# Set-up phase of the conditional-mix and MoE FFN kernel: transposed mixing weights, PSUM bank plan for the weight transposes, and load order

A Trainium2 kernel in raw Bass, reviewed for correctness before it was run.

## The reference

~~~python
import numpy as np
import jax
import jax.numpy as jnp
def _softmax(x, axis=-1):
    return jax.nn.softmax(x, axis=axis)
def _gelu(x):
    return jax.nn.gelu(x, approximate=True)
def _silu(x):
    return jax.nn.silu(x)
def _sigmoid(x):
    return jax.nn.sigmoid(x)
def _layernorm(x, axis=-1, eps=1e-05):
    m = jnp.mean(x, axis=axis, keepdims=True)
    v = jnp.var(x, axis=axis, keepdims=True)
    return (x - m) / jnp.sqrt(v + eps)
def _scatter_add(tgt, idx, src, axis=0):
    return tgt.at[idx].add(src)
def _segment_sum(src, seg, n):
    return jax.ops.segment_sum(src, seg, n)
kernel_name = 'mk_adaln_ffn_d1_seqx_r8_fa1f01'
def setup_inputs(seed: int=0):
    np.random.seed(seed)
    _w = jnp.asarray
    def _rec_inputs():
        import jax
        import jax.numpy as jnp
        _rk = jax.random.key(seed)
        x = -0.000125 + 0.9999 * jax.random.normal(jax.random.fold_in(_rk, 1), (128, 32, 512), jnp.float32)
        _lenS = 32 - jax.random.randint(jax.random.fold_in(_rk, 7), (128,), 0, max(1, 32 // 4) + 1, jnp.int32)
        _lenS2 = 32 - jax.random.randint(jax.random.fold_in(_rk, 8), (128,), 0, max(1, 32 // 4) + 1, jnp.int32)
        cond_128 = 0.0061147 + 1.02565 * jax.random.normal(jax.random.fold_in(_rk, 11), (128, 128), jnp.float32)
        return (x, cond_128)
    x, cond_128 = _rec_inputs()
    def _L0_cond_setup():
        import jax, jax.numpy as jnp
        import numpy as np
        K = 8
        T = 1.0
        D_EMBD = 128
        IN_C = 32
        OUT_C = 32
        BS = 32
        H = 512
        HID = 128
        key = jax.random.key(seed)
        ks = jax.random.split(key, 10)
        s = lambda fan_in: 1.0 / np.sqrt(fan_in)
        return {'x': jax.random.normal(ks[0], (BS, IN_C, H), dtype=jnp.float32), 'embedding': jax.random.normal(ks[1], (BS, D_EMBD), dtype=jnp.float32), 'W0': jax.random.normal(ks[2], (D_EMBD, HID), dtype=jnp.float32) * s(D_EMBD), 'b0': jnp.zeros((HID,), dtype=jnp.float32), 'W1': jax.random.normal(ks[3], (HID, HID), dtype=jnp.float32) * s(HID), 'b1': jnp.zeros((HID,), dtype=jnp.float32), 'W2': jax.random.normal(ks[4], (HID, K), dtype=jnp.float32) * s(HID), 'b2': jnp.zeros((K,), dtype=jnp.float32), 'weight': jax.random.normal(ks[5], (K, OUT_C, IN_C, 1), dtype=jnp.float32) * s(IN_C), 'bias_k': jax.random.normal(ks[6], (K, OUT_C), dtype=jnp.float32) * 0.1}
    _L0_cond_all = _L0_cond_setup()
    _L0_cond_in = {k: v for k, v in _L0_cond_all.items() if k in ('W0', 'b0', 'W1', 'b1', 'W2', 'b2', 'weight', 'bias_k')}
    del _L0_cond_all
    def _L0_ffn_setup():
        import jax, jax.numpy as jnp
        import numpy as np
        E = 8
        R = 8
        DIN = 512
        DOUT = 512
        TOP_K = 2
        SCALING = 2.0
        def _moe_lora(xf, gate_W, A, B):
            gate_probs = jax.nn.softmax(xf @ gate_W.T, axis=-1)
            weights, sel = jax.lax.top_k(gate_probs, TOP_K)
            weights = weights / jnp.sum(weights, axis=-1, keepdims=True)
            T = xf.shape[0]
            w_dense = jnp.zeros((T, E), xf.dtype).at[jnp.arange(T)[:, None], sel].add(weights)
            h = jnp.einsum('td,erd->ter', xf, A)
            h = h * (w_dense[:, :, None] * SCALING)
            return jnp.einsum('ter,eor->to', h, B)
        key = jax.random.key(seed)
        k0, k1, k2, k3, k4 = jax.random.split(key, 5)
        x = jax.random.normal(k0, (4, 256, DIN), jnp.float32)
        W_base = jax.random.normal(k1, (DOUT, DIN), jnp.float32) * 0.02
        gate_W = jax.random.normal(k2, (E, DIN), jnp.float32) * 0.02
        A = jax.random.normal(k3, (E, R, DIN), jnp.float32) * 0.02
        B = jax.random.normal(k4, (E, DOUT, R), jnp.float32) * 0.02
        return {'x': x, 'W_base': W_base, 'gate_W': gate_W, 'A': A, 'B': B}
    _L0_ffn_all = _L0_ffn_setup()
    _L0_ffn_in = {k: v for k, v in _L0_ffn_all.items() if k in ('W_base', 'gate_W', 'A', 'B')}
    del _L0_ffn_all
    return {'x': x, 'cond_128': cond_128, 'L0_cond_W0': _L0_cond_in['W0'], 'L0_cond_b0': _L0_cond_in['b0'], 'L0_cond_W1': _L0_cond_in['W1'], 'L0_cond_b1': _L0_cond_in['b1'], 'L0_cond_W2': _L0_cond_in['W2'], 'L0_cond_b2': _L0_cond_in['b2'], 'L0_cond_weight': _L0_cond_in['weight'], 'L0_cond_bias_k': _L0_cond_in['bias_k'], 'L0_ffn_W_base': _L0_ffn_in['W_base'], 'L0_ffn_gate_W': _L0_ffn_in['gate_W'], 'L0_ffn_A': _L0_ffn_in['A'], 'L0_ffn_B': _L0_ffn_in['B']}
def reference(x, cond_128, L0_cond_W0, L0_cond_b0, L0_cond_W1, L0_cond_b1, L0_cond_W2, L0_cond_b2, L0_cond_weight, L0_cond_bias_k, L0_ffn_W_base, L0_ffn_gate_W, L0_ffn_A, L0_ffn_B):
    import jax
    import jax.numpy as jnp
    def _L0_cond_ref(x, embedding, W0, b0, W1, b1, W2, b2, weight, bias_k):
        import jax, jax.numpy as jnp
        import numpy as np
        K = 8
        T = 1.0
        D_EMBD = 128
        IN_C = 32
        OUT_C = 32
        BS = 32
        H = 512
        HID = 128
        h = jax.nn.gelu(embedding @ W0 + b0, approximate=False)
        h = jax.nn.gelu(h @ W1 + b1, approximate=False)
        att = jax.nn.softmax((h @ W2 + b2) / T, axis=-1)
        agg_w = jnp.einsum('bk,koi->boi', att, weight[..., 0])
        agg_b = att @ bias_k
        out = jnp.einsum('boi,bih->boh', agg_w, x) + agg_b[:, :, None]
        return out
    def _L0_ffn_ref(x, W_base, gate_W, A, B):
        import jax, jax.numpy as jnp
        import numpy as np
        E = 8
        R = 8
        DIN = 512
        DOUT = 512
        TOP_K = 2
        SCALING = 2.0
        def _moe_lora(xf, gate_W, A, B):
            gate_probs = jax.nn.softmax(xf @ gate_W.T, axis=-1)
            weights, sel = jax.lax.top_k(gate_probs, TOP_K)
            weights = weights / jnp.sum(weights, axis=-1, keepdims=True)
            T = xf.shape[0]
            w_dense = jnp.zeros((T, E), xf.dtype).at[jnp.arange(T)[:, None], sel].add(weights)
            h = jnp.einsum('td,erd->ter', xf, A)
            h = h * (w_dense[:, :, None] * SCALING)
            return jnp.einsum('ter,eor->to', h, B)
        xf = x.reshape(-1, x.shape[-1])
        out = xf @ W_base.T + _moe_lora(xf, gate_W, A, B)
        return out.reshape(*x.shape[:-1], DOUT)
    x = x + _L0_ffn_ref(_L0_cond_ref(x, cond_128, L0_cond_W0, L0_cond_b0, L0_cond_W1, L0_cond_b1, L0_cond_W2, L0_cond_b2, L0_cond_weight, L0_cond_bias_k), L0_ffn_W_base, L0_ffn_gate_W, L0_ffn_A, L0_ffn_B)
    return x
_drawn_inputs = setup_inputs
def setup_inputs(seed=0):
    import zlib
    import numpy as np
    out = dict(_drawn_inputs(seed))
    spreads = {'L0_cond_b0': (0.0, 0.8), 'L0_cond_b1': (0.0, 0.662), 'L0_cond_b2': (0.0, 0.632)}
    factors = {'L0_cond_bias_k': 3.467, 'L0_ffn_gate_W': 4.795, 'L0_ffn_A': 4.135, 'L0_ffn_B': 4.178}
    for name, (base, spread) in spreads.items():
        noise = np.random.default_rng([zlib.crc32(name.encode()), seed]).standard_normal(out[name].shape)
        drawn = base * np.exp(spread * noise) if base else spread * noise
        out[name] = jnp.asarray(drawn.astype(out[name].dtype))
    for name, factor in factors.items():
        out[name] = (out[name] * factor).astype(out[name].dtype)
    return out
~~~

## The kernel before

This version passed the check below.

~~~python
import concourse.bass as bass
from concourse import mybir
from contextlib import ExitStack
def adaln_moe_ffn_kernel(nc, x, cond, w0, b0, w1, b1, w2, b2, mix_w, mix_b, w_base, gate_w, lora_a, lora_b, out):
    f32, f32r = mybir.dt.float32, mybir.dt.float32r
    ALU = mybir.AluOpType
    ACT = mybir.ActivationFunctionType
    AX = mybir.AxisListType
    P = 128
    BATCH, CH, D = x.shape
    K = mix_w.shape[0]
    E, R, _ = lora_a.shape
    ER = E * R
    GA = ER + E
    SPT = P // CH
    TILES = BATCH // SPT
    C = D // P
    SLOTS = 4
    GROUPS = TILES // SLOTS
    QUAD = 32
    PARTS = P // QUAD
    HALF = D // 2
    WIDE = D + GA
    LOW = -3.0e38
    OPB = P // CH
    BLOCKS = CH // OPB
    FIRST, OTHERS = slice(0, 2), slice(2, TILES)
    x_tiles = x.rearrange("(t s) c d -> t (s c) d", s=SPT)
    out_tiles = out.rearrange("(t s) c d -> t (s c) d", s=SPT)
    ctx = ExitStack()
    with ctx:
        def sb(name, shape, dt=f32):
            return ctx.enter_context(nc.sbuf_tensor(name, shape, dt))
        def sem(name):
            return ctx.enter_context(nc.semaphore(name))
        ident = sb("ident", [P, P])
        ones = sb("ones", [P, P])
        ones_r = sb("ones_r", [P, P], f32r)
        cond_sb = sb("cond_sb", [P, P])
        condT = sb("condT", [P, P])
        w0_sb = sb("w0_sb", [P, P])
        w1_sb = sb("w1_sb", [P, P])
        w2_sb = sb("w2_sb", [P, K])
        b0_col = sb("b0_col", [P, 1])
        b1_col = sb("b1_col", [P, 1])
        b2_row = sb("b2_row", [1, K])
        h1T = sb("h1T", [P, P])
        h2T = sb("h2T", [P, P])
        att_max = sb("att_max", [P, 1])
        att_neg = sb("att_neg", [P, 1])
        att_exp = sb("att_exp", [P, K])
        att_sum = sb("att_sum", [P, 1])
        att_inv = sb("att_inv", [P, 1])
        att = sb("att", [P, K])
        att_parts = sb("att_parts", [P, PARTS, QUAD])
        attT = sb("attT", [P, BATCH], f32r)
        mix_raw = sb("mix_raw", [P, CH + 1, CH])
        mix_parts = sb("mix_parts", [P, CH + 1, CH], f32r)
        agg_nat = sb("agg_nat", [P, CH + 1, CH])
        warm = sb("warm", [P, 1])
        agg_bd = sb("agg_bd", [P, TILES, SPT, CH])
        agg_b = sb("agg_b", [P, TILES])
        w_nat = sb("w_nat", [P, C, D])
        wT_hi = sb("wT_hi", [P, C, WIDE], f32r)
        wT_lo = sb("wT_lo", [P, C, WIDE], f32r)
        ga_nat = sb("ga_nat", [GA, D])
        b_nat = sb("b_nat", [P, C, ER])
        b_twice = sb("b_twice", [P, C, 2, ER])
        bT_hi = sb("bT_hi", [P, D], f32r)
        bT_lo = sb("bT_lo", [P, D], f32r)
        w_sum = sb("w_sum", [P, D])
        ga_sum = sb("ga_sum", [P, GA])
        x_sb = sb("x_sb", [P, SLOTS, D])
        xb = sb("xb", [P, SLOTS, D])
        xb_part = sb("xb_part", [P, 2, D])
        y_hi = sb("y_hi", [P, 2, C, P], f32r)
        y_lo = sb("y_lo", [P, 2, C, P], f32r)
        ga = sb("ga", [P, GA + 6])
        top8 = sb("top8", [P, 8])
        taken = sb("taken", [P, 8])
        rest = sb("rest", [P, E + 6])
        chosen = sb("chosen", [P, E])
        gap = sb("gap", [P, 2, E])
        gap_exp = sb("gap_exp", [P, 2, E])
        gate = sb("gate", [P, E])
        gate_total = sb("gate_total", [P, 1])
        gate_inv = sb("gate_inv", [P, 1])
        hs = sb("hs", [P, ER])
        hs_parts = sb("hs_parts", [P, 2, 2, ER])
        hsT = sb("hsT", [P, 2, P], f32r)
        o_sb = sb("o_sb", [P, SLOTS, D])
        ps = ctx.enter_context(nc.psum_tensor("ps", [P, 8, 512], f32))
        YT, HT, OA, OB = 0, 2, 4, 6
        ident_ready, ones_ready = sem("ident_ready"), sem("ones_ready")
        raw_zeroed, bd_zeroed, warm_ready = sem("raw_zeroed"), sem("bd_zeroed"), sem("warm_ready")
        fill_step = sem("fill_step")
        cond_in, w0_in, w1_in, w2_in = sem("cond_in"), sem("w0_in"), sem("w1_in"), sem("w2_in")
        mixb_in, b0_in, b1_in, b2_in = sem("mixb_in"), sem("b0_in"), sem("b1_in"), sem("b2_in")
        mix_in, ga_in, b_in = sem("mix_in"), sem("ga_in"), sem("b_in")
        w_in = [sem(f"w_in{a}") for a in range(C)]
        mix_hi_ready, mix_parted, mixb_ready = sem("mix_hi_ready"), sem("mix_parted"), sem("mixb_ready")
        condT_ps, condT_ready = sem("condT_ps"), sem("condT_ready")
        h_ps, h_ready = sem("h_ps"), sem("h_ready")
        logits_ps, att_step, att_exp_ready = sem("logits_ps"), sem("att_step"), sem("att_exp_ready")
        att_ready, attT_ps, attT_ready = sem("att_ready"), sem("attT_ps"), sem("attT_ready")
        wT_ps, w_hi_ready, w_lo_ready = sem("wT_ps"), sem("w_hi_ready"), sem("w_lo_ready")
        gaT_ps, ga_hi_ready, ga_lo_ready = sem("gaT_ps"), sem("ga_hi_ready"), sem("ga_lo_ready")
        b_copied, bT_ps, b_hi_ready, b_lo_ready = sem("b_copied"), sem("bT_ps"), sem("b_hi_ready"), sem("b_lo_ready")
        nat_ps, nat_by_act, nat_by_dve = sem("nat_ps"), sem("nat_by_act"), sem("nat_by_dve")
        aggT_ps, agg_by_act, agg_by_dve = sem("aggT_ps"), sem("agg_by_act"), sem("agg_by_dve")
        aggb_ps, aggb_ready = sem("aggb_ps"), sem("aggb_ready")
        wsum_ps, wsum_ready, gasum_ps, gasum_ready = sem("wsum_ps"), sem("wsum_ready"), sem("gasum_ps"), sem("gasum_ready")
        x_in = [sem(f"x_in{k}") for k in range(SLOTS)]
        stored = [sem(f"stored{k}") for k in range(SLOTS)]
        mixed = sem("mixed")
        yhi_ready, ylo_ready = sem("yhi_ready"), sem("ylo_ready")
        ga_done = sem("ga_done")
        gate_step = sem("gate_step")
        gap_ready, gap_exp_ready = sem("gap_ready"), sem("gap_exp_ready")
        hs_ready, hsT_ps, hsT_ready = sem("hs_ready"), sem("hsT_ps"), sem("hsT_ready")
        lora_done, half_ready, out_ready = sem("lora_done"), sem("half_ready"), sem("out_ready")
        xb_step, xb_ready = sem("xb_step"), sem("xb_ready")
        hs_step = sem("hs_step")
        LINKS = 8
        block = ctx.enter_context(nc.Block())
        @block.sync
        def _(sp):
            sp.dma_start(cond_sb[:], cond).then_inc(cond_in, 16)
            sp.dma_start(w0_sb[:], w0).then_inc(w0_in, 16)
            sp.dma_start(w1_sb[:], w1).then_inc(w1_in, 16)
            sp.dma_start(w2_sb[:], w2).then_inc(w2_in, 16)
            sp.wait_ge(raw_zeroed, 1)
            for q in range(PARTS):
                rows = slice(q * QUAD, q * QUAD + K)
                sp.dma_start(mix_raw[rows, 0:CH, :], mix_w.rearrange("k o i a -> k o (i a)")).then_inc(mix_in, 16)
            for a in range(C):
                sp.dma_start(w_nat[:, a], w_base[a * P:(a + 1) * P, :]).then_inc(w_in[a], 16)
            for q in range(PARTS):
                sp.dma_start(mix_raw[q * QUAD:q * QUAD + K, CH, :], mix_b).then_inc(mixb_in, 16)
            for a in range(C):
                sp.dma_start(b_nat[:, a].rearrange("p (e r) -> p e r", e=E),
                             lora_b.rearrange("e (a p) r -> a p e r", p=P)[a]).then_inc(b_in, 16)
            for k in range(SLOTS):
                sp.dma_start(x_sb[:, k], x_tiles[k]).then_inc(x_in[k], 16)
            def step(t, k, first, last, turn):
                if not first:
                    sp.wait_ge(out_ready, t)
                    sp.dma_start(out_tiles[t - 1], o_sb[:, (k - 1) % SLOTS]).then_inc(stored[(k - 1) % SLOTS], 16)
                if not turn:
                    sp.wait_ge(mixed, t + 1)
                    sp.wait_ge(xb_ready, t + 1)
                    sp.dma_start(x_sb[:, k], x_tiles[t + SLOTS]).then_inc(x_in[k], 16)
            for k in range(SLOTS):
                step(k, k, k == 0, False, False)
            with sp.Fori(1, GROUPS - 1) as g:
                for k in range(SLOTS):
                    step(g * SLOTS + k, k, False, False, False)
            for k in range(SLOTS):
                step((GROUPS - 1) * SLOTS + k, k, False, k == SLOTS - 1, True)
            sp.wait_ge(half_ready, TILES)
            sp.dma_start(out_tiles[TILES - 1][:, HALF:D], o_sb[:, SLOTS - 1, HALF:D]).then_inc(stored[SLOTS - 1], 16)
            sp.wait_ge(out_ready, TILES)
            sp.dma_start(out_tiles[TILES - 1][:, 0:HALF], o_sb[:, SLOTS - 1, 0:HALF]).then_inc(stored[SLOTS - 1], 16)
            for k in range(SLOTS - 1):
                sp.wait_ge(stored[k], 16 * GROUPS)
            sp.wait_ge(stored[SLOTS - 1], 16 * (GROUPS + 1))
        @block.gpsimd
        def _(pool):
            nc.gpsimd.memset(ident[:], 0.0).then_inc(fill_step, 1)
            pool.dma_start(b0_col[:], b0.rearrange("(p a) -> p a", a=1)).then_inc(b0_in, 16)
            pool.wait_ge(fill_step, 1)
            nc.gpsimd.affine_select(out=ident[:], in_=ident[:], compare_op=ALU.not_equal, fill=1.0, base=0,
                                    pattern=[[-1, P]], channel_multiplier=1).then_inc(ident_ready, 1)
            pool.dma_start(b1_col[:], b1.rearrange("(p a) -> p a", a=1)).then_inc(b1_in, 16)
            pool.dma_start(b2_row[:], b2.rearrange("(a k) -> a k", a=1)).then_inc(b2_in, 16)
            nc.gpsimd.memset(ones[:], 1.0).then_inc(ones_ready, 1)
            nc.gpsimd.memset(att_parts[:], 0.0).then_inc(ones_ready, 1)
            nc.gpsimd.memset(ones_r[:].bitcast(f32), 1.0).then_inc(ones_ready, 1)
            pool.dma_start(ga_nat[0:ER, :], lora_a.rearrange("e r d -> (e r) d")).then_inc(ga_in, 16)
            pool.dma_start(ga_nat[ER:GA, :], gate_w).then_inc(ga_in, 16)
            half = TILES // 2
            nc.gpsimd.memset(agg_bd[:, half:TILES], 0.0).then_inc(bd_zeroed, 1)
            pool.wait_ge(mixb_in, 16 * PARTS)
            nc.gpsimd.tensor_copy(mix_parts[:, CH], mix_raw[:, CH]).then_inc(fill_step, 1)
            pool.wait_ge(fill_step, 2)
            los = slice(P // 2, P)
            nc.gpsimd.tensor_tensor(mix_parts[los, CH], mix_raw[los, CH], mix_parts[los, CH].bitcast(f32),
                                    ALU.subtract).then_inc(mixb_ready, 1)
            pool.wait_ge(mixb_ready, 1)
            nc.gpsimd.memset(ga[:], LOW).then_inc(ones_ready, 1)
            nc.gpsimd.memset(taken[:], LOW).then_inc(ones_ready, 1)
            pool.wait_ge(b_in, 16 * C)
            nc.gpsimd.tensor_copy(b_twice[:, :, 0], b_nat[:]).then_inc(b_copied, 1)
            nc.gpsimd.tensor_copy(b_twice[:, :, 1], b_nat[:]).then_inc(b_copied, 1)
            pool.wait_ge(wsum_ready, 1)
            pool.wait_ge(aggb_ready, SPT)
            def step(t, k, turn, peeled):
                pool.wait_ge(x_in[k], 16 * turn + 16)
                nc.gpsimd.tensor_tensor(xb_part[:, k % 2], w_sum[:],
                                        agg_b[:, bass.ds(t, 1)].to_broadcast([P, D]), ALU.mult).then_inc(xb_step, 1)
                pool.wait_ge(xb_step, t + 1)
                if not peeled:
                    pool.wait_ge(out_ready, t - SLOTS + 1)
                nc.gpsimd.tensor_tensor(xb[:, k], xb_part[:, k % 2], x_sb[:, k], ALU.add).then_inc(xb_ready, 1)
            for k in range(SLOTS):
                step(k, k, 0, True)
            with pool.Fori(1, GROUPS) as g:
                for k in range(SLOTS):
                    step(g * SLOTS + k, k, g, False)
        def agg_pieces(o, tiles):
            for s in range(SPT):
                src = ps[o * CH:(o + 1) * CH, 4:6, :].rearrange("p a n -> p (a n)") \
                    .rearrange("p (j t s) -> p s t j", s=SPT, t=TILES)[:, s, tiles]
                dst = agg_bd[s * CH:(s + 1) * CH, :, s, :].rearrange("p t (j o) -> p o t j", o=OPB)[:, o, tiles]
                yield dst, src
        @block.scalar
        def _(act):
            act.wait_ge(warm_ready, 1)
            nc.scalar.activation(warm[:], warm[:], ACT.Gelu)
            def w_hi(a):
                act.wait_ge(wT_ps, a + 1)
                nc.scalar.activation(wT_hi[:, :, a * P:(a + 1) * P], ps[:, 2 + a % 2, :].rearrange("p (c n) -> p c n", c=C),
                                     ACT.Copy).then_inc(w_hi_ready, 1)
            act.wait_ge(h_ps, 1)
            act.wait_ge(b0_in, 16)
            nc.scalar.activation(h1T[:], ps[:, 0, P:2 * P], ACT.Gelu, bias=b0_col[:]).then_inc(h_ready, 1)
            act.wait_ge(h_ps, 2)
            act.wait_ge(b1_in, 16)
            nc.scalar.activation(h2T[:], ps[:, 0, 2 * P:3 * P], ACT.Gelu, bias=b1_col[:]).then_inc(h_ready, 1)
            act.wait_ge(att_step, 2)
            nc.scalar.activation(att_exp[:], ps[:, 0, 3 * P:3 * P + K], ACT.Exp, bias=att_neg[:],
                                 accum_out=att_sum[:]).then_inc(att_exp_ready, 1)
            w_hi(0)
            w_hi(1)
            act.wait_ge(nat_ps, 1)
            nc.scalar.copy(agg_nat[:, 0:CH // 2].rearrange("p o i -> p (o i)"), ps[:, 4, :]).then_inc(nat_by_act, 1)
            act.wait_ge(nat_ps, 3)
            nc.scalar.copy(agg_nat[:, CH], ps[:, 0, P:P + CH]).then_inc(nat_by_act, 1)
            act.wait_ge(gaT_ps, 1)
            nc.scalar.activation(wT_hi[:, :, D:WIDE], ps[:, 1, 0:C * GA].rearrange("p (c n) -> p c n", c=C),
                                 ACT.Copy).then_inc(ga_hi_ready, 1)
            act.wait_ge(bd_zeroed, 2)
            act.wait_ge(aggT_ps, 1)
            def spread(tiles):
                for o in (2, 3):
                    for dst, src in agg_pieces(o, tiles):
                        nc.scalar.copy(dst, src).then_inc(agg_by_act, 1)
            spread(FIRST)
            w_hi(2)
            w_hi(3)
            def yhi(t, k):
                act.wait_ge(mixed, t + 1)
                nc.scalar.activation(y_hi[:, k % 2], ps[:, YT + k % 2, :].rearrange("p (c n) -> p c n", c=C),
                                     ACT.Copy).then_inc(yhi_ready, 1)
            def copy_hsT(t, k):
                act.wait_ge(hsT_ps, t + 1)
                nc.scalar.activation(hsT[:, k % 2], ps[:, HT, 0:P], ACT.Copy, scale=2.0).then_inc(hsT_ready, 1)
            yhi(0, 0)
            act.wait_ge(aggb_ps, 1)
            for s in range(SPT):
                nc.scalar.copy(agg_b[s * CH:(s + 1) * CH, :], ps[0:CH, 7, 0:BATCH]
                                      .rearrange("p (t s) -> p s t", s=SPT)[:, s]).then_inc(aggb_ready, 1)
            spread(OTHERS)
            yhi(1, 1)
            act.wait_ge(bT_ps, 1)
            nc.scalar.activation(bT_hi[:], ps[:, 7, :], ACT.Copy).then_inc(b_hi_ready, 1)
            act.wait_ge(gasum_ps, 1)
            nc.scalar.activation(ga_sum[:], ps[:, 2, P:P + GA], ACT.Copy).then_inc(gasum_ready, 1)
            act.wait_ge(wsum_ps, 1)
            nc.scalar.activation(w_sum[:], ps[:, 3, :], ACT.Copy).then_inc(wsum_ready, 1)
            def step(t, k, first, last):
                if not first:
                    copy_hsT(t - 1, (k - 1) % SLOTS)
                act.wait_ge(gap_ready, t + 1)
                nc.scalar.activation(gap_exp[:, k % 2], gap[:, k % 2], ACT.Exp).then_inc(gap_exp_ready, 1)
                if not last:
                    yhi(t + 2, k)
            for k in range(SLOTS):
                step(k, k, k == 0, False)
            with act.Fori(1, GROUPS - 1) as g:
                for k in range(SLOTS):
                    step(g * SLOTS + k, k, False, False)
            for k in range(SLOTS):
                step((GROUPS - 1) * SLOTS + k, k, False, k >= SLOTS - 2)
            copy_hsT(TILES - 1, SLOTS - 1)
        @block.vector
        def _(dve):
            nc.vector.memset(warm[:], 0.0).then_inc(warm_ready, 1)
            nc.vector.memset(mix_raw[:], 0.0).then_inc(raw_zeroed, 1)
            half = TILES // 2
            nc.vector.memset(agg_bd[:, 0:half // 2], 0.0)
            dve.wait_ge(condT_ps, 1)
            nc.vector.tensor_copy(condT[:], ps[:, 0, 0:P]).then_inc(condT_ready, 1)
            nc.vector.memset(agg_bd[:, half // 2:half], 0.0).then_inc(bd_zeroed, 1)
            def w_lo(a):
                dve.wait_ge(w_hi_ready, a + 1)
                cols = slice(a * P, (a + 1) * P)
                nc.vector.tensor_tensor(wT_lo[:, :, cols], ps[:, 2 + a % 2, :].rearrange("p (c n) -> p c n", c=C),
                                        wT_hi[:, :, cols].bitcast(f32), ALU.subtract).then_inc(w_lo_ready, 1)
            dve.wait_ge(mix_in, 16 * PARTS)
            nc.vector.tensor_copy(mix_parts[:, 0:CH], mix_raw[:, 0:CH]).then_inc(mix_hi_ready, 1)
            dve.wait_ge(mix_hi_ready, 1)
            los, half = slice(P // 2, P), CH // 2
            nc.vector.tensor_tensor(mix_parts[los, 0:half], mix_raw[los, 0:half], mix_parts[los, 0:half].bitcast(f32),
                                    ALU.subtract).then_inc(mix_parted, 1)
            dve.wait_ge(logits_ps, 1)
            nc.vector.reduce_max(att_max[:], ps[:, 0, 3 * P:3 * P + K], AX.X).then_inc(att_step, 1)
            dve.wait_ge(att_step, 1)
            nc.vector.tensor_scalar(att_neg[:], att_max[:], -1.0, None, ALU.mult).then_inc(att_step, 1)
            nc.vector.tensor_tensor(mix_parts[los, half:CH], mix_raw[los, half:CH], mix_parts[los, half:CH].bitcast(f32),
                                    ALU.subtract).then_inc(mix_parted, 1)
            dve.wait_ge(att_exp_ready, 1)
            nc.vector.reciprocal(att_inv[:], att_sum[:]).then_inc(att_step, 1)
            dve.wait_ge(att_step, 3)
            nc.vector.tensor_scalar(att[:], att_exp[:], att_inv[:], None, ALU.mult).then_inc(att_step, 1)
            dve.wait_ge(att_step, 4)
            dve.wait_ge(ones_ready, 2)
            pairs = att_parts[:].rearrange("p (a h) n -> p a h n", h=2)
            twice = att[:].rearrange("p (a n) -> p a n", a=1).to_broadcast([P, 2, K])
            nc.vector.tensor_copy(pairs[:, :, 0, 0:K].bitcast(f32r), twice).then_inc(att_step, 1)
            dve.wait_ge(att_step, 5)
            nc.vector.tensor_tensor(pairs[:, :, 1, 0:K], twice, pairs[:, :, 0, 0:K], ALU.subtract).then_inc(att_ready, 1)
            dve.wait_ge(attT_ps, 1)
            nc.vector.tensor_copy(attT[:], ps[:, 0, 0:BATCH]).then_inc(attT_ready, 1)
            w_lo(0)
            dve.wait_ge(nat_ps, 2)
            nc.vector.tensor_copy(agg_nat[:, CH // 2:CH].rearrange("p o i -> p (o i)"), ps[:, 5, :]).then_inc(nat_by_dve, 1)
            w_lo(1)
            dve.wait_ge(ga_hi_ready, 1)
            nc.vector.tensor_tensor(wT_lo[:, :, D:WIDE], ps[:, 1, 0:C * GA].rearrange("p (c n) -> p c n", c=C),
                                    wT_hi[:, :, D:WIDE].bitcast(f32), ALU.subtract).then_inc(ga_lo_ready, 1)
            dve.wait_ge(bd_zeroed, 2)
            dve.wait_ge(aggT_ps, 1)
            def spread(tiles):
                for o in (0, 1):
                    for dst, src in agg_pieces(o, tiles):
                        nc.vector.tensor_copy(dst, src).then_inc(agg_by_dve, 1)
            spread(FIRST)
            w_lo(2)
            w_lo(3)
            def ylo(t, k):
                dve.wait_ge(yhi_ready, t + 1)
                nc.vector.tensor_tensor(y_lo[:, k % 2], ps[:, YT + k % 2, :].rearrange("p (c n) -> p c n", c=C),
                                        y_hi[:, k % 2].bitcast(f32), ALU.subtract).then_inc(ylo_ready, 1)
            def link(ins, t, n):
                ins.then_inc(gate_step, 1)
                dve.wait_ge(gate_step, LINKS * t + n)
            def choose(t, k):
                bank, gp = OB + k % 2, k % 2
                scalar = agg_b[:, bass.ds(t, 1)]
                dve.wait_ge(ga_done, t + 1)
                link(nc.vector.scalar_tensor_tensor(
                    out=ga[:, ER:GA], in0=ga_sum[:, ER:GA], scalar=scalar,
                    in1=ps[:, bank, HALF + ER:HALF + GA], op0=ALU.mult, op1=ALU.add), t, 1)
                nc.vector.scalar_tensor_tensor(
                    out=ga[:, 0:ER], in0=ga_sum[:, 0:ER], scalar=scalar,
                    in1=ps[:, bank, HALF:HALF + ER], op0=ALU.mult, op1=ALU.add).then_inc(gate_step, 1)
                link(nc.vector.max(top8[:], ga[:, ER:GA]), t, 3)
                link(nc.vector.tensor_copy(taken[:, 0:2], top8[:, 0:2]), t, 4)
                nc.vector.tensor_scalar(gap[:, gp], ga[:, ER:GA], top8[:, 0:1], None, ALU.subtract).then_inc(gap_ready, 1)
                link(nc.vector.match_replace(rest[:], taken[:], ga[:, ER:GA + 6], LOW), t, 5)
                nc.vector.tensor_tensor(chosen[:], rest[:, 0:E], ga[:, ER:GA], ALU.not_equal).then_inc(gate_step, 1)
            def scale(t, k):
                gp = k % 2
                dve.wait_ge(gate_step, LINKS * t + 6)
                dve.wait_ge(gap_exp_ready, t + 1)
                link(nc.vector.scalar_tensor_tensor(out=gate[:], in0=gap_exp[:, gp], scalar=1.0, in1=chosen[:],
                                                    op0=ALU.mult, op1=ALU.mult, accum_out=gate_total[:]), t, 7)
                link(nc.vector.reciprocal(gate_inv[:], gate_total[:]), t, 8)
                nc.vector.scalar_tensor_tensor(
                    out=hs[:].rearrange("p (e r) -> p e r", e=E), in0=ga[:, 0:ER].rearrange("p (e r) -> p e r", e=E),
                    scalar=gate_inv[:], in1=gate[:].rearrange("p (e a) -> p e a", a=1).to_broadcast([P, E, R]),
                    op0=ALU.mult, op1=ALU.mult).then_inc(hs_step, 1)
                dve.wait_ge(hs_step, 2 * t + 1)
                nc.vector.tensor_copy(hs_parts[:, gp, 0].bitcast(f32r), hs[:]).then_inc(hs_step, 1)
                dve.wait_ge(hs_step, 2 * t + 2)
                nc.vector.tensor_tensor(hs_parts[:, gp, 1], hs[:], hs_parts[:, gp, 0], ALU.subtract).then_inc(hs_ready, 1)
            def finish(t, k, turn, peeled):
                dve.wait_ge(lora_done, 2 * t + 1)
                dve.wait_ge(xb_ready, t + 1)
                if not peeled:
                    dve.wait_ge(stored[k], 16 * turn)
                nc.vector.tensor_tensor(o_sb[:, k, HALF:D], ps[:, OB + k % 2, 0:HALF], xb[:, k, HALF:D],
                                        ALU.add).then_inc(half_ready, 1)
                dve.wait_ge(lora_done, 2 * t + 2)
                nc.vector.tensor_tensor(o_sb[:, k, 0:HALF], ps[:, OA + k % 2, 0:HALF], xb[:, k, 0:HALF],
                                        ALU.add).then_inc(out_ready, 1)
            ylo(0, 0)
            spread(OTHERS)
            ylo(1, 1)
            dve.wait_ge(b_hi_ready, 1)
            nc.vector.tensor_tensor(bT_lo[:], ps[:, 7, :], bT_hi[:].bitcast(f32), ALU.subtract).then_inc(b_lo_ready, 1)
            dve.wait_ge(gasum_ready, 1)
            dve.wait_ge(aggb_ready, SPT)
            dve.wait_ge(ones_ready, 5)
            def step(t, k, turn, first, last, peeled):
                choose(t, k)
                if last and k == SLOTS - 1:
                    scale(t, k)
                if not first:
                    back = 1 if k == 0 else 0
                    finish(t - 1, (k - 1) % SLOTS, turn - back, peeled)
                if not (last and k == SLOTS - 1):
                    scale(t, k)
                if not last:
                    ylo(t + 2, k)
            for k in range(SLOTS):
                step(k, k, 0, k == 0, False, True)
            for k in range(SLOTS):
                step(SLOTS + k, k, 1, False, False, k == 0)
            with dve.Fori(2, GROUPS - 1) as g:
                for k in range(SLOTS):
                    step(g * SLOTS + k, k, g, False, False, False)
            for k in range(SLOTS):
                step((GROUPS - 1) * SLOTS + k, k, GROUPS - 1, False, k >= SLOTS - 2, False)
            finish(TILES - 1, SLOTS - 1, GROUPS - 1, False)
        @block.tensor
        def _(pe):
            def turn_w(a):
                pe.wait_ge(w_in[a], 16)
                if a >= 2:
                    pe.wait_ge(w_lo_ready, a - 1)
                for c in range(C):
                    last = nc.tensor.transpose(ps[:, 2 + a % 2, c * P:(c + 1) * P], w_nat[:, a, c * P:(c + 1) * P],
                                               ident[:])
                last.then_inc(wT_ps, 1)
            pe.wait_ge(ident_ready, 1)
            pe.wait_ge(cond_in, 16)
            nc.tensor.transpose(ps[:, 0, 0:P], cond_sb[:], ident[:]).then_inc(condT_ps, 1)
            pe.wait_ge(condT_ready, 1)
            pe.wait_ge(w0_in, 16)
            nc.tensor.matmul(ps[:, 0, P:2 * P], w0_sb[:], condT[:], start=True, stop=True).then_inc(h_ps, 1)
            pe.wait_ge(h_ready, 1)
            pe.wait_ge(w1_in, 16)
            nc.tensor.matmul(ps[:, 0, 2 * P:3 * P], w1_sb[:], h1T[:], start=True, stop=True).then_inc(h_ps, 1)
            pe.wait_ge(h_ready, 2)
            pe.wait_ge(w2_in, 16)
            pe.wait_ge(b2_in, 16)
            pe.wait_ge(ones_ready, 1)
            nc.tensor.matmul(ps[:, 0, 3 * P:3 * P + K], h2T[:], w2_sb[:], start=True, stop=False)
            nc.tensor.matmul(ps[:, 0, 3 * P:3 * P + K], ones[0:1, :], b2_row[:], start=False, stop=True).then_inc(logits_ps, 1)
            turn_w(0)
            turn_w(1)
            pe.wait_ge(att_ready, 1)
            nc.tensor.transpose(ps[:, 0, 0:BATCH], att_parts[:].rearrange("p a n -> p (a n)"), ident[:]).then_inc(attT_ps, 1)
            pe.wait_ge(attT_ready, 1)
            pe.wait_ge(mix_parted, 2)
            half = CH // 2
            nc.tensor.matmul(ps[:, 4, :], attT[:], mix_parts[:, 0:half].rearrange("p o i -> p (o i)"),
                             start=True, stop=True).then_inc(nat_ps, 1)
            nc.tensor.matmul(ps[:, 5, :], attT[:], mix_parts[:, half:CH].rearrange("p o i -> p (o i)"),
                             start=True, stop=True).then_inc(nat_ps, 1)
            pe.wait_ge(mixb_ready, 1)
            nc.tensor.matmul(ps[:, 0, P:P + CH], attT[:], mix_parts[:, CH], start=True, stop=True).then_inc(nat_ps, 1)
            pe.wait_ge(ga_in, 32)
            for c in range(C):
                last = nc.tensor.transpose(ps[:, 1, c * GA:(c + 1) * GA], ga_nat[:, c * P:(c + 1) * P],
                                           ident[0:GA, 0:GA])
            last.then_inc(gaT_ps, 1)
            for j in range(BLOCKS):
                if j == 0:
                    pe.wait_ge(nat_by_act, 1)
                if j == BLOCKS // 2:
                    pe.wait_ge(nat_by_dve, 1)
                last = nc.tensor.transpose(ps[:, 4 + j // 4, (j % 4) * P:(j % 4 + 1) * P],
                                           agg_nat[:, j * OPB:(j + 1) * OPB].rearrange("p o i -> p (o i)"), ident[:])
            last.then_inc(aggT_ps, 1)
            pe.wait_ge(nat_by_act, 2)
            nc.tensor.transpose(ps[0:CH, 7, 0:BATCH], agg_nat[:, CH], ident[:]).then_inc(aggb_ps, 1)
            turn_w(2)
            turn_w(3)
            def mix(t, k, turn):
                pe.wait_ge(x_in[k], 16 * turn + 16)
                rhs = agg_bd[:].rearrange("p t s o -> p t (s o)")[:, bass.ds(t, 1), :].rearrange("p t n -> p (t n)")
                for c in range(C):
                    last = nc.tensor.matmul(ps[:, YT + k % 2, c * P:(c + 1) * P], x_sb[:, k, c * P:(c + 1) * P],
                                            rhs, start=True, stop=True)
                last.then_inc(mixed, 1)
            def base(t, k, out, cols, terms=range(3)):
                for term in terms:
                    if term == 2:
                        pe.wait_ge(ylo_ready, t + 1)
                    y, w = (y_lo if term == 2 else y_hi), (wT_lo if term == 1 else wT_hi)
                    for c in range(C):
                        last = nc.tensor.matmul(out, y[:, k % 2, c], w[:, c, cols], start=(term == 0 and c == 0),
                                                stop=(term == 2 and c == C - 1))
                return last
            def lora(t, k):
                pe.wait_ge(hsT_ready, t + 1)
                for bank, cols in ((OB, slice(HALF, D)), (OA, slice(0, HALF))):
                    out = ps[:, bank + k % 2, 0:HALF]
                    nc.tensor.matmul(out, hsT[:, k % 2], bT_hi[:, cols], start=False, stop=False, skip_group_check=True)
                    nc.tensor.matmul(out, hsT[:, k % 2], bT_lo[:, cols], start=False, stop=True,
                                     skip_group_check=True).then_inc(lora_done, 1)
            def turn_hs(t, k):
                pe.wait_ge(hs_ready, t + 1)
                nc.tensor.transpose(ps[:, HT, 0:P], hs_parts[:, k % 2].rearrange("p h n -> p (h n)"),
                                    ident[:]).then_inc(hsT_ps, 1)
            def turn_b():
                pe.wait_ge(b_copied, 2)
                pe.wait_ge(aggb_ready, SPT)
                for a in range(C):
                    last = nc.tensor.transpose(ps[:, 7, a * P:(a + 1) * P],
                                               b_twice[:, a].rearrange("p h n -> p (h n)"), ident[:])
                last.then_inc(bT_ps, 1)
            def sum_rows(out, cols):
                for c in range(C):
                    nc.tensor.matmul(out, ones_r[:], wT_hi[:, c, cols], start=(c == 0), stop=False)
                    last = nc.tensor.matmul(out, ones_r[:], wT_lo[:, c, cols], start=False, stop=(c == C - 1))
                return last
            def step(t, k, turn, first, last, peeled):
                if first:
                    pe.wait_ge(w_lo_ready, C)
                pe.wait_ge(yhi_ready, t + 1)
                if peeled and not first:
                    pe.wait_ge(b_lo_ready, 1)
                if not peeled:
                    pe.wait_ge(half_ready, t - 1)
                base(t, k, ps[:, OB + k % 2, 0:HALF + GA], slice(HALF, WIDE)).then_inc(ga_done, 1)
                if first:
                    turn_b()
                    sum_rows(ps[:, 2, P:P + GA], slice(D, WIDE)).then_inc(gasum_ps, 1)
                    sum_rows(ps[:, 3, :], slice(0, D)).then_inc(wsum_ps, 1)
                    pe.wait_ge(agg_by_act, 4 * SPT)
                    pe.wait_ge(agg_by_dve, 4 * SPT)
                else:
                    turn_hs(t - 1, (k - 1) % SLOTS)
                if not peeled:
                    pe.wait_ge(out_ready, t - 1)
                out, cols = ps[:, OA + k % 2, 0:HALF], slice(0, HALF)
                split = 1 if last else 2
                base(t, k, out, cols, range(split))
                if not first:
                    lora(t - 1, (k - 1) % SLOTS)
                base(t, k, out, cols, range(split, 3))
                if not last:
                    mix(t + 2, (k + 2) % SLOTS, turn + (1 if k >= SLOTS - 2 else 0))
            pe.wait_ge(agg_by_act, 2 * SPT)
            pe.wait_ge(agg_by_dve, 2 * SPT)
            mix(0, 0, 0)
            pe.wait_ge(ga_lo_ready, 1)
            mix(1, 1, 0)
            pe.wait_ge(ones_ready, 3)
            for k in range(SLOTS):
                step(k, k, 0, k == 0, False, k < 2)
            with pe.Fori(1, GROUPS - 1) as g:
                for k in range(SLOTS):
                    step(g * SLOTS + k, k, g, False, False, False)
            for k in range(SLOTS):
                step((GROUPS - 1) * SLOTS + k, k, GROUPS - 1, False, k >= SLOTS - 2, False)
            turn_hs(TILES - 1, SLOTS - 1)
            lora(TILES - 1, SLOTS - 1)
_INS = ["x", "cond_128", "L0_cond_W0", "L0_cond_b0", "L0_cond_W1", "L0_cond_b1", "L0_cond_W2", "L0_cond_b2",
        "L0_cond_weight", "L0_cond_bias_k", "L0_ffn_W_base", "L0_ffn_gate_W", "L0_ffn_A", "L0_ffn_B"]
def kernel(**inputs):
    import numpy as _np
    import concourse.bacc as _bacc
    from concourse import mybir as _mybir
    from concourse.bass_utils import run_bass_kernel_spmd as _run
    nc = _bacc.Bacc("TRN2", target_bir_lowering=False, num_devices=1)
    arrays, args = {}, []
    for name in _INS:
        a = _np.ascontiguousarray(inputs[name])
        arrays[f"in_{name}_dram"] = a
        args.append(nc.dram_tensor(f"in_{name}_dram", a.shape, _mybir.dt.from_np(a.dtype), kind="ExternalInput").ap())
    args.append(nc.dram_tensor("out_dram", inputs["x"].shape, _mybir.dt.float32, kind="ExternalOutput").ap())
    adaln_moe_ffn_kernel(nc, *args)
    r = _run(nc, [arrays], core_ids=[0])
    return r.results[0]["out_dram"]
~~~

## The change

The per-sample mixing matrices are now produced already transposed: the mixture weights become the stationary operand and the transposed attention the moving one. This drops the natural-layout product, its copies out of PSUM and the eight transposes. The four base-weight transposes each get their own PSUM bank through `WT = (2, 3, 6, 7)`, so the TensorEngine no longer waits for a bank to drain. The mixed bias moves to spare columns of bank 1 beside the gate/LoRA transposes, and the first two input tiles are loaded earlier.

~~~diff
--- before.py
+++ after.py
@@ -55,9 +55,8 @@
         att_parts = sb("att_parts", [P, PARTS, QUAD])
         attT = sb("attT", [P, BATCH], f32r)
         mix_raw = sb("mix_raw", [P, CH + 1, CH])
         mix_parts = sb("mix_parts", [P, CH + 1, CH], f32r)
-        agg_nat = sb("agg_nat", [P, CH + 1, CH])
         warm = sb("warm", [P, 1])
         agg_bd = sb("agg_bd", [P, TILES, SPT, CH])
         agg_b = sb("agg_b", [P, TILES])
         w_nat = sb("w_nat", [P, C, D])
@@ -90,8 +89,9 @@
         hsT = sb("hsT", [P, 2, P], f32r)
         o_sb = sb("o_sb", [P, SLOTS, D])
         ps = ctx.enter_context(nc.psum_tensor("ps", [P, 8, 512], f32))
         YT, HT, OA, OB = 0, 2, 4, 6
+        WT = (2, 3, 6, 7)
         ident_ready, ones_ready = sem("ident_ready"), sem("ones_ready")
         raw_zeroed, bd_zeroed, warm_ready = sem("raw_zeroed"), sem("bd_zeroed"), sem("warm_ready")
         fill_step = sem("fill_step")
         cond_in, w0_in, w1_in, w2_in = sem("cond_in"), sem("w0_in"), sem("w1_in"), sem("w2_in")
@@ -105,9 +105,8 @@
         att_ready, attT_ps, attT_ready = sem("att_ready"), sem("attT_ps"), sem("attT_ready")
         wT_ps, w_hi_ready, w_lo_ready = sem("wT_ps"), sem("w_hi_ready"), sem("w_lo_ready")
         gaT_ps, ga_hi_ready, ga_lo_ready = sem("gaT_ps"), sem("ga_hi_ready"), sem("ga_lo_ready")
         b_copied, bT_ps, b_hi_ready, b_lo_ready = sem("b_copied"), sem("bT_ps"), sem("b_hi_ready"), sem("b_lo_ready")
-        nat_ps, nat_by_act, nat_by_dve = sem("nat_ps"), sem("nat_by_act"), sem("nat_by_dve")
         aggT_ps, agg_by_act, agg_by_dve = sem("aggT_ps"), sem("agg_by_act"), sem("agg_by_dve")
         aggb_ps, aggb_ready = sem("aggb_ps"), sem("aggb_ready")
         wsum_ps, wsum_ready, gasum_ps, gasum_ready = sem("wsum_ps"), sem("wsum_ready"), sem("gasum_ps"), sem("gasum_ready")
         x_in = [sem(f"x_in{k}") for k in range(SLOTS)]
@@ -136,12 +135,14 @@
             for a in range(C):
                 sp.dma_start(w_nat[:, a], w_base[a * P:(a + 1) * P, :]).then_inc(w_in[a], 16)
             for q in range(PARTS):
                 sp.dma_start(mix_raw[q * QUAD:q * QUAD + K, CH, :], mix_b).then_inc(mixb_in, 16)
+            for k in range(2):
+                sp.dma_start(x_sb[:, k], x_tiles[k]).then_inc(x_in[k], 16)
             for a in range(C):
                 sp.dma_start(b_nat[:, a].rearrange("p (e r) -> p e r", e=E),
                              lora_b.rearrange("e (a p) r -> a p e r", p=P)[a]).then_inc(b_in, 16)
-            for k in range(SLOTS):
+            for k in range(2, SLOTS):
                 sp.dma_start(x_sb[:, k], x_tiles[k]).then_inc(x_in[k], 16)
             def step(t, k, first, last, turn):
                 if not first:
                     sp.wait_ge(out_ready, t)
@@ -218,9 +219,9 @@
             act.wait_ge(warm_ready, 1)
             nc.scalar.activation(warm[:], warm[:], ACT.Gelu)
             def w_hi(a):
                 act.wait_ge(wT_ps, a + 1)
-                nc.scalar.activation(wT_hi[:, :, a * P:(a + 1) * P], ps[:, 2 + a % 2, :].rearrange("p (c n) -> p c n", c=C),
+                nc.scalar.activation(wT_hi[:, :, a * P:(a + 1) * P], ps[:, WT[a], :].rearrange("p (c n) -> p c n", c=C),
                                      ACT.Copy).then_inc(w_hi_ready, 1)
             act.wait_ge(h_ps, 1)
             act.wait_ge(b0_in, 16)
             nc.scalar.activation(h1T[:], ps[:, 0, P:2 * P], ACT.Gelu, bias=b0_col[:]).then_inc(h_ready, 1)
@@ -231,15 +232,8 @@
             nc.scalar.activation(att_exp[:], ps[:, 0, 3 * P:3 * P + K], ACT.Exp, bias=att_neg[:],
                                  accum_out=att_sum[:]).then_inc(att_exp_ready, 1)
             w_hi(0)
             w_hi(1)
-            act.wait_ge(nat_ps, 1)
-            nc.scalar.copy(agg_nat[:, 0:CH // 2].rearrange("p o i -> p (o i)"), ps[:, 4, :]).then_inc(nat_by_act, 1)
-            act.wait_ge(nat_ps, 3)
-            nc.scalar.copy(agg_nat[:, CH], ps[:, 0, P:P + CH]).then_inc(nat_by_act, 1)
-            act.wait_ge(gaT_ps, 1)
-            nc.scalar.activation(wT_hi[:, :, D:WIDE], ps[:, 1, 0:C * GA].rearrange("p (c n) -> p c n", c=C),
-                                 ACT.Copy).then_inc(ga_hi_ready, 1)
             act.wait_ge(bd_zeroed, 2)
             act.wait_ge(aggT_ps, 1)
             def spread(tiles):
                 for o in (2, 3):
@@ -247,20 +241,23 @@
                         nc.scalar.copy(dst, src).then_inc(agg_by_act, 1)
             spread(FIRST)
             w_hi(2)
             w_hi(3)
+            act.wait_ge(aggb_ps, 1)
+            for s in range(SPT):
+                nc.scalar.copy(agg_b[s * CH:(s + 1) * CH, :], ps[0:CH, 1, 3 * P:3 * P + BATCH]
+                                      .rearrange("p (t s) -> p s t", s=SPT)[:, s]).then_inc(aggb_ready, 1)
+            act.wait_ge(gaT_ps, 1)
+            nc.scalar.activation(wT_hi[:, :, D:WIDE], ps[:, 1, 0:C * GA].rearrange("p (c n) -> p c n", c=C),
+                                 ACT.Copy).then_inc(ga_hi_ready, 1)
             def yhi(t, k):
                 act.wait_ge(mixed, t + 1)
                 nc.scalar.activation(y_hi[:, k % 2], ps[:, YT + k % 2, :].rearrange("p (c n) -> p c n", c=C),
                                      ACT.Copy).then_inc(yhi_ready, 1)
             def copy_hsT(t, k):
                 act.wait_ge(hsT_ps, t + 1)
                 nc.scalar.activation(hsT[:, k % 2], ps[:, HT, 0:P], ACT.Copy, scale=2.0).then_inc(hsT_ready, 1)
             yhi(0, 0)
-            act.wait_ge(aggb_ps, 1)
-            for s in range(SPT):
-                nc.scalar.copy(agg_b[s * CH:(s + 1) * CH, :], ps[0:CH, 7, 0:BATCH]
-                                      .rearrange("p (t s) -> p s t", s=SPT)[:, s]).then_inc(aggb_ready, 1)
             spread(OTHERS)
             yhi(1, 1)
             act.wait_ge(bT_ps, 1)
             nc.scalar.activation(bT_hi[:], ps[:, 7, :], ACT.Copy).then_inc(b_hi_ready, 1)
@@ -294,9 +291,9 @@
             nc.vector.memset(agg_bd[:, half // 2:half], 0.0).then_inc(bd_zeroed, 1)
             def w_lo(a):
                 dve.wait_ge(w_hi_ready, a + 1)
                 cols = slice(a * P, (a + 1) * P)
-                nc.vector.tensor_tensor(wT_lo[:, :, cols], ps[:, 2 + a % 2, :].rearrange("p (c n) -> p c n", c=C),
+                nc.vector.tensor_tensor(wT_lo[:, :, cols], ps[:, WT[a], :].rearrange("p (c n) -> p c n", c=C),
                                         wT_hi[:, :, cols].bitcast(f32), ALU.subtract).then_inc(w_lo_ready, 1)
             dve.wait_ge(mix_in, 16 * PARTS)
             nc.vector.tensor_copy(mix_parts[:, 0:CH], mix_raw[:, 0:CH]).then_inc(mix_hi_ready, 1)
             dve.wait_ge(mix_hi_ready, 1)
@@ -322,14 +319,9 @@
             nc.vector.tensor_tensor(pairs[:, :, 1, 0:K], twice, pairs[:, :, 0, 0:K], ALU.subtract).then_inc(att_ready, 1)
             dve.wait_ge(attT_ps, 1)
             nc.vector.tensor_copy(attT[:], ps[:, 0, 0:BATCH]).then_inc(attT_ready, 1)
             w_lo(0)
-            dve.wait_ge(nat_ps, 2)
-            nc.vector.tensor_copy(agg_nat[:, CH // 2:CH].rearrange("p o i -> p (o i)"), ps[:, 5, :]).then_inc(nat_by_dve, 1)
             w_lo(1)
-            dve.wait_ge(ga_hi_ready, 1)
-            nc.vector.tensor_tensor(wT_lo[:, :, D:WIDE], ps[:, 1, 0:C * GA].rearrange("p (c n) -> p c n", c=C),
-                                    wT_hi[:, :, D:WIDE].bitcast(f32), ALU.subtract).then_inc(ga_lo_ready, 1)
             dve.wait_ge(bd_zeroed, 2)
             dve.wait_ge(aggT_ps, 1)
             def spread(tiles):
                 for o in (0, 1):
@@ -337,8 +329,11 @@
                         nc.vector.tensor_copy(dst, src).then_inc(agg_by_dve, 1)
             spread(FIRST)
             w_lo(2)
             w_lo(3)
+            dve.wait_ge(ga_hi_ready, 1)
+            nc.vector.tensor_tensor(wT_lo[:, :, D:WIDE], ps[:, 1, 0:C * GA].rearrange("p (c n) -> p c n", c=C),
+                                    wT_hi[:, :, D:WIDE].bitcast(f32), ALU.subtract).then_inc(ga_lo_ready, 1)
             def ylo(t, k):
                 dve.wait_ge(yhi_ready, t + 1)
                 nc.vector.tensor_tensor(y_lo[:, k % 2], ps[:, YT + k % 2, :].rearrange("p (c n) -> p c n", c=C),
                                         y_hi[:, k % 2].bitcast(f32), ALU.subtract).then_inc(ylo_ready, 1)
@@ -417,12 +412,10 @@
         @block.tensor
         def _(pe):
             def turn_w(a):
                 pe.wait_ge(w_in[a], 16)
-                if a >= 2:
-                    pe.wait_ge(w_lo_ready, a - 1)
                 for c in range(C):
-                    last = nc.tensor.transpose(ps[:, 2 + a % 2, c * P:(c + 1) * P], w_nat[:, a, c * P:(c + 1) * P],
+                    last = nc.tensor.transpose(ps[:, WT[a], c * P:(c + 1) * P], w_nat[:, a, c * P:(c + 1) * P],
                                                ident[:])
                 last.then_inc(wT_ps, 1)
             pe.wait_ge(ident_ready, 1)
             pe.wait_ge(cond_in, 16)
@@ -444,32 +437,23 @@
             pe.wait_ge(att_ready, 1)
             nc.tensor.transpose(ps[:, 0, 0:BATCH], att_parts[:].rearrange("p a n -> p (a n)"), ident[:]).then_inc(attT_ps, 1)
             pe.wait_ge(attT_ready, 1)
             pe.wait_ge(mix_parted, 2)
-            half = CH // 2
-            nc.tensor.matmul(ps[:, 4, :], attT[:], mix_parts[:, 0:half].rearrange("p o i -> p (o i)"),
-                             start=True, stop=True).then_inc(nat_ps, 1)
-            nc.tensor.matmul(ps[:, 5, :], attT[:], mix_parts[:, half:CH].rearrange("p o i -> p (o i)"),
-                             start=True, stop=True).then_inc(nat_ps, 1)
-            pe.wait_ge(mixb_ready, 1)
-            nc.tensor.matmul(ps[:, 0, P:P + CH], attT[:], mix_parts[:, CH], start=True, stop=True).then_inc(nat_ps, 1)
+            for j in range(BLOCKS):
+                last = nc.tensor.matmul(ps[:, 4 + j // 4, (j % 4) * P:(j % 4 + 1) * P],
+                                        mix_parts[:, j * OPB:(j + 1) * OPB].rearrange("p o i -> p (o i)"), attT[:],
+                                        start=True, stop=True)
+            last.then_inc(aggT_ps, 1)
+            turn_w(2)
+            turn_w(3)
             pe.wait_ge(ga_in, 32)
             for c in range(C):
                 last = nc.tensor.transpose(ps[:, 1, c * GA:(c + 1) * GA], ga_nat[:, c * P:(c + 1) * P],
                                            ident[0:GA, 0:GA])
             last.then_inc(gaT_ps, 1)
-            for j in range(BLOCKS):
-                if j == 0:
-                    pe.wait_ge(nat_by_act, 1)
-                if j == BLOCKS // 2:
-                    pe.wait_ge(nat_by_dve, 1)
-                last = nc.tensor.transpose(ps[:, 4 + j // 4, (j % 4) * P:(j % 4 + 1) * P],
-                                           agg_nat[:, j * OPB:(j + 1) * OPB].rearrange("p o i -> p (o i)"), ident[:])
-            last.then_inc(aggT_ps, 1)
-            pe.wait_ge(nat_by_act, 2)
-            nc.tensor.transpose(ps[0:CH, 7, 0:BATCH], agg_nat[:, CH], ident[:]).then_inc(aggb_ps, 1)
-            turn_w(2)
-            turn_w(3)
+            pe.wait_ge(mixb_ready, 1)
+            nc.tensor.matmul(ps[0:CH, 1, 3 * P:3 * P + BATCH], mix_parts[:, CH], attT[:],
+                             start=True, stop=True).then_inc(aggb_ps, 1)
             def mix(t, k, turn):
                 pe.wait_ge(x_in[k], 16 * turn + 16)
                 rhs = agg_bd[:].rearrange("p t s o -> p t (s o)")[:, bass.ds(t, 1), :].rearrange("p t n -> p (t n)")
                 for c in range(C):
@@ -497,9 +481,8 @@
                 nc.tensor.transpose(ps[:, HT, 0:P], hs_parts[:, k % 2].rearrange("p h n -> p (h n)"),
                                     ident[:]).then_inc(hsT_ps, 1)
             def turn_b():
                 pe.wait_ge(b_copied, 2)
-                pe.wait_ge(aggb_ready, SPT)
                 for a in range(C):
                     last = nc.tensor.transpose(ps[:, 7, a * P:(a + 1) * P],
                                                b_twice[:, a].rearrange("p h n -> p (h n)"), ident[:])
                 last.then_inc(bT_ps, 1)
@@ -538,8 +521,9 @@
             pe.wait_ge(agg_by_act, 2 * SPT)
             pe.wait_ge(agg_by_dve, 2 * SPT)
             mix(0, 0, 0)
             pe.wait_ge(ga_lo_ready, 1)
+            pe.wait_ge(aggb_ready, SPT)
             mix(1, 1, 0)
             pe.wait_ge(ones_ready, 3)
             for k in range(SLOTS):
                 step(k, k, 0, k == 0, False, k < 2)
~~~

## The check

The check is the build for the chip, then a run in the instruction-level simulator with its race detector on. The run must end, and the outputs must be finite and agree with the reference within bounds. The ways it can end:

A. it passes
B. a data race: two accesses to the same memory (SBUF, PSUM or DRAM) that nothing orders, a PSUM bank conflict among them
C. a semaphore race: a wait that different increments can meet, or an increment or clear that is not ordered with a wait and can change what the wait sees
D. deadlock or hang: instructions wait on each other for ever, whether the build finds the cycle, the simulator stops, or the run times out
E. NaN or inf turns up in an output or on the way
F. wrong values: finite, but they differ from the reference by more than the check allows
G. a read of memory that was never written or still holds another tile's data, or an access out of bounds
H. the build refuses the kernel: no space, an operand or instruction that the hardware rules do not allow, or a check of the builder such as low-precision accumulation
I. the chip stops the program with an error

## The review, before the run

**Layout of the new product.** The stationary operand `mix_parts[:, j*OPB:(j+1)*OPB]` is [128, 4·32] and `attT[:]` is [128, 128]. The output is therefore partition (o i), column batch. Block j lands at bank `4 + j // 4`, columns (j%4)·128. `agg_pieces` reads banks 4:6 as `(j t s)` with partitions `o*CH`, which is the layout the old transposes left. The contraction still pairs hi/lo attention with hi/lo weights over four quadrants. The other rows are zero, from the memsets of `mix_raw` and `att_parts`. The numbers are the same as before.

**Inputs of that product.** `attT_ready` and `mix_parted` ≥ 2 precede it. DVE waits on `mix_hi_ready` before the subtractions, so the hi rows are covered too. The bias column is read only after `mixb_ready`.

**Bank 1, the most delicate place.** The `ga` transposes fill columns 0:288 (4·72) and the bias product fills 384:512, so they do not overlap. Its `start=True` clears written-bits, not data, as the Trainium skill's PSUM page says.
- PE writes the bias after the `ga` transposes. ACT first touches bank 1 after `act.wait_ge(aggb_ps, 1)`, so it cannot read while PE is still writing.
- DVE reads the bank only after `ga_hi_ready`, which follows ACT's last read there.
- `mix(1, 1, 0)` overwrites the bank behind both `ga_lo_ready` and the new `aggb_ready, SPT`. The four ACT copies give exactly four increments.

**Banks 6 and 7.** `turn_w(2)` and `turn_w(3)` are their first users, so the dropped wait in `turn_w` guarded nothing that remains. The next writers are `base` of step 0 (bank 6) and `turn_b` (bank 7). Both follow `pe.wait_ge(w_lo_ready, C)`. DVE's fourth `w_lo` itself waits for `w_hi_ready` 4, so ACT's reads are ordered as well. The wait removed from `turn_b` protected the bias in bank 7, which no longer lives there.

**Banks 2 and 3.** They are written once by `turn_w(0)` and `turn_w(1)`, then by `sum_rows` after the same `w_lo_ready` wait.

**Banks 4 and 5.** ACT reads quadrants 2, 3 and DVE reads quadrants 0, 1. Each makes 8 increments for `FIRST` and 8 for `OTHERS`. PE waits for 8 before `mix(0)` and 16 before writing `OA`.

**Bank 0.** `mix(0)` follows `attT_ready`. The logits readers are covered through `att_exp_ready` and `att_ready`, and the hidden-layer reads through `h_ready`.

**Deadlock walk.**
- PE runs: aggT, `turn_w(2)`, `turn_w(3)`, `ga`, bias, `mix(0)`, `mix(1)`.
- ACT runs: `w_hi(0)`, `w_hi(1)`, spread, `w_hi(2)`, `w_hi(3)`, bias copies, ga hi, `yhi(0)`.
- DVE runs: `w_lo(0)`, `w_lo(1)`, spread, `w_lo(2)`, `w_lo(3)`, ga lo, `ylo(0)`.
- Each wait is met by an earlier item of another list. `mixb_ready` needs only Pool, the loads and DVE's memset of `mix_raw`, and the bias copies precede `yhi(0)`.

**Load order.** `x_in[0]` and `x_in[1]` move ahead of `b_in`. Each `x_in[k]` still gets 16 per load, and `b_in` is only waited on at its total of 64.

**Removed names.** `agg_nat`, `nat_ps`, `nat_by_act`, `nat_by_dve` and the PE-local `half` have no remaining uses.

**Steady loop.** It is untouched. `wT_hi` and `wT_lo` columns `D:WIDE` are ready before `base`, because PE has passed `ga_lo_ready`.

**Least trust.** The bias product is the first float32r matmul here with fewer than 128 output columns (M = 32). It starts at partition 0 with an even N of 128. The PSUM page describes float32r as forcing the full column group, with only written quadrants affected, so M = 32 should be accepted. A builder restriction is the remaining suspicion.

Chances: A 0.88, B 0.03, C 0.01, D 0.02, E 0.01, F 0.02, G 0.01, H 0.02, I 0.00.

Forecast: A

## The result

The version passed the check.

## An earlier try

An earlier version of this change failed with a data race:

~~~text
PsumBankConflict: PSUM bank conflict (core 0): DVE READ(ps) and the earlier Activation READ(ps) both use PSUM bank 1, partitions 0-31, and nothing orders them: the earlier instruction is Activation instruction #21 and engine DVE is only synchronized with Activation instructions through #17. Two engines may not access one 2048-byte PSUM bank within the same 32-partition quadrant at the same time, reads included and whether or not their bytes overlap (here partitions 0-31 on Activation and 0-127 on DVE): the bank is one single-ported RAM per partition and the hardware does not arbitrate. On trn2 the NEFF runs to completion and NRT reports TRAINIUM_NC_ERROR_TYPE_PSUM_COLLISION (NRT_EXEC_COMPLETED_WITH_ERR, code 1004), a colliding read can return corrupted data and a colliding Activation or DVE write is mostly dropped; measured for every pairing of a PE write, an Activation read or write and a DVE read or write in one block, clean across quadrants and across banks. Order the two with a semaphore wait, or put them on different banks. (neuron-cc's scheduler fences such pairs, in a pass concourse does not run; Tile serializes the accesses to each PSUM bank.)
[cut]
~~~

From that version to this one:

~~~diff
--- before.py
+++ after.py
@@ -242,13 +242,13 @@
             spread(FIRST)
             w_hi(2)
             w_hi(3)
-            act.wait_ge(gaT_ps, 1)
-            nc.scalar.activation(wT_hi[:, :, D:WIDE], ps[:, 1, 0:C * GA].rearrange("p (c n) -> p c n", c=C),
-                                 ACT.Copy).then_inc(ga_hi_ready, 1)
             act.wait_ge(aggb_ps, 1)
             for s in range(SPT):
                 nc.scalar.copy(agg_b[s * CH:(s + 1) * CH, :], ps[0:CH, 1, 3 * P:3 * P + BATCH]
                                       .rearrange("p (t s) -> p s t", s=SPT)[:, s]).then_inc(aggb_ready, 1)
+            act.wait_ge(gaT_ps, 1)
+            nc.scalar.activation(wT_hi[:, :, D:WIDE], ps[:, 1, 0:C * GA].rearrange("p (c n) -> p c n", c=C),
+                                 ACT.Copy).then_inc(ga_hi_ready, 1)
             def yhi(t, k):
                 act.wait_ge(mixed, t + 1)
                 nc.scalar.activation(y_hi[:, k % 2], ps[:, YT + k % 2, :].rearrange("p (c n) -> p c n", c=C),
@@ -443,9 +443,6 @@
                                         mix_parts[:, j * OPB:(j + 1) * OPB].rearrange("p o i -> p (o i)"), attT[:],
                                         start=True, stop=True)
             last.then_inc(aggT_ps, 1)
-            pe.wait_ge(mixb_ready, 1)
-            nc.tensor.matmul(ps[0:CH, 1, 3 * P:3 * P + BATCH], mix_parts[:, CH], attT[:],
-                             start=True, stop=True).then_inc(aggb_ps, 1)
             turn_w(2)
             turn_w(3)
             pe.wait_ge(ga_in, 32)
@@ -453,6 +450,9 @@
                 last = nc.tensor.transpose(ps[:, 1, c * GA:(c + 1) * GA], ga_nat[:, c * P:(c + 1) * P],
                                            ident[0:GA, 0:GA])
             last.then_inc(gaT_ps, 1)
+            pe.wait_ge(mixb_ready, 1)
+            nc.tensor.matmul(ps[0:CH, 1, 3 * P:3 * P + BATCH], mix_parts[:, CH], attT[:],
+                             start=True, stop=True).then_inc(aggb_ps, 1)
             def mix(t, k, turn):
                 pe.wait_ge(x_in[k], 16 * turn + 16)
                 rhs = agg_bd[:].rearrange("p t s o -> p t (s o)")[:, bass.ds(t, 1), :].rearrange("p t n -> p (t n)")
~~~

## Why

**Bank 1: the place that decided it.** It holds two products: the gate/LoRA transposes in columns 0:288 and the mixed bias in columns 384:512. ACT reads both and DVE reads the first. Disjoint columns do not help, because the detector's rule covers the whole bank per 32-partition quadrant, reads included.

In the version that passed, three facts order the accesses.
- PE issues the `ga_nat` transposes, then `pe.wait_ge(mixb_ready, 1)` and the bias product, whose completion raises `aggb_ps`. PE's last set-up write to bank 1 is therefore the one ACT waits for before it touches the bank.
- ACT's first touch of bank 1 follows `act.wait_ge(aggb_ps, 1)`. It makes the four `agg_b` copies and then the `wT_hi[:, :, D:WIDE]` copy, which raises `ga_hi_ready`.
- DVE reads the bank only after `dve.wait_ge(ga_hi_ready, 1)`. That signal now comes from ACT's last read of the set-up data in the bank.

`mix(1, 1, 0)` then overwrites the bank behind `ga_lo_ready` and `aggb_ready, SPT`. In this order the first already implies the second, since the `agg_b` copies precede the copy that raises `ga_hi_ready`.

**What the earlier try shows.** There ACT raised `ga_hi_ready` first and made the `agg_b` copies afterwards. DVE's subtraction, on partitions 0-127, could meet those copies on partitions 0-31.

The tool's numbers fit a count from 1 that skips waits: warm-up 1, `h1T` 2, `h2T` 3, `att_exp` 4, `w_hi(0)` and `w_hi(1)` 5-6, `spread(FIRST)` 7-14, `w_hi(2)` and `w_hi(3)` 15-16, ga copy 17, `agg_b` copies 18-21. DVE was "only synchronized with Activation instructions through #17", and the conflict was with "#21".

**Why PE moved too.** The repair swaps the order on both engines. Suppose only ACT had been swapped while PE still issued bias, `turn_w(2)`, `turn_w(3)`, ga. Then `aggb_ps` would let ACT read bank 1 while PE could still be writing the ga transposes there (not run). With only PE swapped, the DVE/ACT pair would stay unordered (not run).

**Banks 6 and 7.** With `WT = (2, 3, 6, 7)` each weight transpose is the first user of its bank, so the wait dropped from `turn_w` has nothing left to protect. The next writers are `base` of step 0 in bank 6 and `turn_b` in bank 7. Both come after `pe.wait_ge(w_lo_ready, C)`, and the fourth `w_lo` waits for the fourth `w_hi_ready`. `turn_b` could lose its `aggb_ready` wait because the bias has left bank 7.

**Banks 4 and 5.** ACT reads `o in (2, 3)`, partitions 64-127, and DVE reads `o in (0, 1)`, partitions 0-63. They share banks but no quadrant. Had the two split by bank columns instead of by `o`, they could have met in one quadrant (not run).

**Values.** `mix_parts` as stationary operand and `attT` as moving operand give partition (o i) and batch along the columns, with block j at bank `4 + j // 4`. That is what `agg_pieces` indexes. Swapped operands would have given batch on the partitions and wrong mixing matrices (not run).

**What the evidence does not settle.** The pass shows agreement within bounds, not bit equality with the version before. No run isolates the banks 4-7 changes or the earlier loads of `x_tiles`.

## On a chip

The simulator pass does not show how the chip rounds these float32r products, in particular the new one with 32 output partitions (M = 32); nothing shown measures that. The bank plan rests on firmer ground: the Trainium skill's PSUM page reports that different engines on different quadrants of one bank ran clean on trn2, which is how ACT and DVE share banks 4 and 5. Nothing shown says whether the change is faster on a chip.

## The review in hindsight

The forecast was right. The deciding step was the bank 1 section, which established two orders at once: "PE writes the bias after the `ga` transposes", so `aggb_ps` covers both writes, and DVE reads "only after `ga_hi_ready`, which follows ACT's last read there". The second statement is exactly what was false in the earlier try, where the `agg_b` copies came after that signal.

The place named for least trust was the float32r product with 32 output partitions (M = 32), as a possible builder restriction. The build and the simulator accepted it. The earlier failure shows that the order of ACT's reads in bank 1 was the more fragile part, though the review had already called that bank "the most delicate place" and closed it.

One claim is stronger than its support: "The numbers are the same as before." The terms and the contraction are the same, but the operands changed roles and no run shows bit equality. The review also counted the `aggb_ready` wait as a guard for bank 1 without noting that `ga_lo_ready` already implies it in this order.

## What to carry to other kernels

When two results are packed into one PSUM bank, list every engine that reads or writes the bank and check each pair per 32-partition quadrant, reads against reads included; disjoint columns do not separate them. A wait that hands the bank to another engine must cover the holder's last access to the bank in the quadrants that engine touches, not just the access to the piece it wants. Where a producer and a reader both handle two pieces of one bank, check the order on each engine: here the passing version changed both.
